# A change to a kernel

A Trainium2 kernel in raw Bass. Each change is traced through the code before it is run; then its result is given, and at the end why.

## The inputs

From the reference program:

~~~python
kernel_name = 'mk_prb_d2_jaxref_r8_6604c0'
~~~

The reference program's inputs, by name, type and shape:

~~~text
L0_attn_x: float32 [16, 512, 128]
L0_attn_W: float32 [128, 128]
L0_attn_k_norm_w: float32 [8]
L0_attn_o_norm_w: float32 [128]
L0_attn_o_norm_b: float32 [128]
L0_attn_eta_raw: float32 [16]
L0_attn_lam_logit: float32 [16]
L0_ffn_w1_w: float32 [512, 128]
L0_ffn_w1_s: float32 [512]
L0_ffn_w2_w: float32 [512, 128]
L0_ffn_w2_s: float32 [512]
L0_ffn_h1_w: float32 [512, 512]
L0_ffn_h1_s: float32 [512]
L0_ffn_h2_w: float32 [512, 512]
L0_ffn_h2_s: float32 [512]
L0_ffn_w3_w: float32 [128, 512]
L0_ffn_w3_s: float32 [128]
L1_attn_Wq: float32 [128, 128]
L1_attn_bq: float32 [128]
L1_attn_Wk: float32 [128, 128]
L1_attn_bk: float32 [128]
L1_attn_Wv: float32 [128, 128]
L1_attn_bv: float32 [128]
L1_attn_Wo: float32 [128, 128]
L1_attn_bo: float32 [128]
L1_attn_gamma: float32 [16]
L1_ffn_W: float32 [128, 128]
L1_ffn_b: float32 [128]
L1_ffn_V_r: float32 [128, 32]
L1_ffn_C: float32 [128, 32]
~~~

## The kernel

This version passes the check below. Parts that the changes do not touch are left out, as marked.

~~~python
import concourse.bass as bass
from concourse import mybir
from contextlib import ExitStack
F32 = mybir.dt.float32
F32R = mybir.dt.float32r
I32 = mybir.dt.int32
ALU = mybir.AluOpType
ACT = mybir.ActivationFunctionType
AX = mybir.AxisListType
B, L, D = 16, 512, 128
H, DH = 16, 8
HID = 512
P = 128
NT = L // P
NB = HID // P
RANK = 32
# ... lines 17 to 23 stand in the diff
W1, W2, H1, H2, W3 = 0, NB, 2 * NB, 2 * NB + NB * NB, 2 * NB + 2 * NB * NB
NW = W3 + NB
def build(nc, io, out):
    scr = {}
    for name in ("xnT", "P", "K", "R", "fac", "W", "ffnT"):
        rows = B + 1 if name in ("xnT", "ffnT") else B
        scr[name] = nc.dram_tensor("scratch_" + name, [rows, P, L], F32).ap()
    with ExitStack() as ctx:
        c = constants(nc, ctx)
        setup(nc, io, c)
# ... lines 34 to 38 left out
def constants(nc, ctx):
    c = Tiles()
    def sb(name, shape, dt=F32):
        return ctx.enter_context(nc.sbuf_tensor(name, shape, dt))
    c.ident = sb("ident", [P, P])
    c.head_ones = sb("head_ones", [P, P])
    c.tri = sb("tri", [P, P])
    c.w_hi = sb("w_hi", [P, NW, P], F32R)
    c.w_lo = sb("w_lo", [P, NW, P], F32R)
    c.ws_t = sb("ws_t", [P, P])
# ... lines 49 to 55 left out
    c.knw = sb("knw", [P, 1])
    c.gate = sb("gate", [P, 1])
    c.pfac = sb("pfac", [P, BLK])
    c.kfac = sb("kfac", [P, BLK])
# ... lines 60 to 65 left out
    c.eps_rms = sb("eps_rms", [P, 1])
    c.flag = sb("flag", [1, 1], I32)
    return c
def setup(nc, io, c):
    ctx = ExitStack()
    with ctx:
        def sb(name, shape, dt=F32):
            return ctx.enter_context(nc.sbuf_tensor(name, shape, dt))
        def sem(name):
            return ctx.enter_context(nc.semaphore(name))
# ... lines 76 to 81 left out
        par = sb("par", [P, 4])
# ... lines 83 to 86 left out
        peaks = sb("peaks", [P, NW // NB])
        peak = sb("peak", [P, 1])
        ftmp = sb("ftmp", [1, 2])
        ps = [ctx.enter_context(nc.psum_tensor(f"ps_set{i}", [P, 4, P], F32)) for i in range(2)]
        ps_s = ctx.enter_context(nc.psum_tensor("ps_small", [P, 4, P], F32))
        ps_d = ctx.enter_context(nc.psum_tensor("ps_dec", [P, 4, P], F32))
# ... lines 93 to 96 left out
        hi_done = sem("s_hi")
        lo_done = sem("s_lo")
# ... lines 99 to 111 left out
        NG = len(groups)
        loads = []
        def add(dst, src):
            loads.append((dst, src))
# ... lines 116 to 120 left out
        for n, name in enumerate(("L0_attn_W", "L1_attn_Wq", "L1_attn_Wk", "L1_attn_Wv", "L1_attn_Wo", "L1_ffn_W")):
            add(nats[:, n, :], io[name])
        add(natr[:, 0, :], io["L1_ffn_V_r"])
        add(natr[:, 1, :], io["L1_ffn_C"])
        for dst, name in ((c.s1, "L0_ffn_w1_s"), (c.s2, "L0_ffn_w2_s"), (c.t1, "L0_ffn_h1_s"), (c.t2, "L0_ffn_h2_s")):
            add(dst[:, :], io[name].rearrange("(o p) -> p o", p=P))
        add(c.s3[:, :], io["L0_ffn_w3_s"].rearrange("(p o) -> p o", o=1))
        for n, name in enumerate(("L1_attn_bq", "L1_attn_bk", "L1_attn_bv")):
            add(c.b_second[:, n * P:(n + 1) * P], io[name].partition_broadcast(P))
        add(c.b_second[:, 3 * P:4 * P], io["L1_attn_bo"].partition_broadcast(P))
# ... lines 131 to 143 stand in the diff
            def _(sp):
                for dst, src in loads[0::2]:
                    sp.dma_start(dst, src).then_inc(loaded, 16)
            @block.gpsimd
            def _(pool):
                pool.memset(c.ident[:, :], 0.0).then_inc(pool_chain, 1)
                pool.memset(c.head_ones[:, :], 1.0).then_inc(pool_chain, 1)
                pool.memset(c.tri[:, :], 1.0).then_inc(pool_chain, 1)
                pool.memset(c.eps_ln[:, :], LN_EPS)
                pool.memset(c.eps_rms[:, :], F32_EPS).then_inc(pool_chain, 1)
# ... lines 154 to 159 left out
                pool.affine_select(out=heads, in_=heads, compare_op=ALU.is_ge, fill=0.0,
                                   base=0, pattern=[[-DH, H], [0, DH]], channel_multiplier=1).then_inc(pool_chain, 1)
                pool.wait_ge(pool_chain, 5)
                pool.affine_select(out=heads, in_=heads, compare_op=ALU.is_ge, fill=0.0,
                                   base=DH - 1, pattern=[[DH, H], [0, DH]], channel_multiplier=-1).then_inc(const_done, 1)
            @block.tensor
            def _(pe):
                pe.wait_ge(const_done, 1)
                pe.wait_ge(loaded, NL)
                for g, blocks in enumerate(groups):
                    if g >= 2:
                        pe.wait_ge(lo_done, g - 1)
                    for n, b in enumerate(blocks):
                        last = nc.tensor.transpose(ps[g % 2][:, n, :], b, c.ident[:, :])
                    last.then_inc(tr_done, 1)
                for n in range(4):
                    last = nc.tensor.transpose(ps_s[:, n, :], nats[:, n, :], c.ident[:, :])
                last.then_inc(small_tr, 1)
# ... lines 178 to 180 left out
                nc.tensor.transpose(ps_s[0:RANK, 2, :], natr[:, 1, :], c.ident[:, :]).then_inc(small_tr, 1)
# ... lines 182 to 185 left out
                for n in range(NT):
                    last = nc.tensor.transpose(ps_d[:, n, :], dec_t[:, n * P:(n + 1) * P], c.ident[:, :])
# ... lines 188 to 192 left out
            def _(act):
# ... lines 194 to 199 left out
                for g in range(NG):
                    act.wait_ge(tr_done, g + 1)
                    act.activation(c.w_hi[:, NB * g:NB * g + NB, :], ps[g % 2][:, :, :], ACT.Copy).then_inc(hi_done, 1)
                act.wait_ge(small_tr, 1)
                act.activation(c.ws_t[:, :], ps_s[:, 0, :], ACT.Copy).then_inc(small_cp, 1)
                act.activation(c.w_second[:, 0:3 * P].rearrange("p (n k) -> p n k", n=3), ps_s[:, 1:4, :], ACT.Copy).then_inc(small_cp, 1)
                act.wait_ge(small_tr, 2)
                act.activation(c.wo_t[:, :], ps_s[:, 0, :], ACT.Copy).then_inc(small_cp, 1)
                act.activation(vr_t[:, :, :], ps_s[0:RANK, 1:3, :], ACT.Copy).then_inc(small_cp, 1)
# ... lines 209 to 213 left out
            def _(dve):
                chain = [0]
                def link(ins):
                    chain[0] += 1
                    ins.then_inc(vec, 1)
                    dve.wait_ge(vec, chain[0])
# ... lines 220 to 226 left out
                link(dve.tensor_scalar(work[:, 7:8], work[:, 3:4], -1.0, 1.0, ALU.mult, ALU.add))
                link(dve.tensor_tensor(work[:, 8:9], work[:, 7:8], work[:, 1:2], ALU.mult))
                link(dve.tensor_scalar(c.gate[:, :], work[:, 8:9], 1.0 / DH, None, ALU.mult))
                link(dve.memset(c.kfac[:, 3:4], 1.0))
                link(dve.tensor_scalar(c.pfac[:, 0:1], c.gate[:, :], work[:, 3:4], None, ALU.mult))
                for i in range(1, BLK):
                    link(dve.tensor_scalar(c.pfac[:, i:i + 1], c.pfac[:, i - 1:i], work[:, 3:4], None, ALU.mult))
                    link(dve.tensor_scalar(c.kfac[:, 3 - i:4 - i], c.kfac[:, 4 - i:5 - i], work[:, 3:4], None, ALU.mult))
                link(dve.tensor_tensor(work[:, 9:10], work[:, 4:5], work[:, 4:5], ALU.mult))
                link(dve.tensor_tensor(c.lam4[:, :], work[:, 9:10], work[:, 9:10], ALU.mult))
# ... lines 237 to 476 stand in the diff
    BPS = L // BLK // SLOTS
    BSEG = SEG // BLK
    SPS = BSEG // BPS
    NSEG = L // SEG
    with ctx:
        def sb(name, shape, dt=F32):
            return ctx.enter_context(nc.sbuf_tensor(name, shape, dt))
        def sem(name):
            return ctx.enter_context(nc.semaphore(name))
# ... lines 486 to 515 left out
        x_in = sem("f_x_in")
# ... lines 517 to 528 left out
        with nc.Block() as block:
            @block.sync
            def _(sp):
                def load(seg, u):
                    sp.wait_ge(seg_done, seg + 1)
                    for tile, name in ((seg_p, "P"), (seg_k, "K"), (seg_r, "R")):
                        for g in range(G):
                            sp.dma_start(tile[u][:, g, :, :], over_groups(name)[:, g, :, bass.ds(seg * SEG, SEG)]
                                         ).then_inc(seg_in[u], 16)
                def store(seg, u):
                    sp.wait_ge(seg_done, seg + 3)
                    for g in range(G):
                        sp.dma_start(over_groups("W")[:, g, :, bass.ds(seg * SEG, SEG)], seg_w[u][:, g, :, :]
                                     ).then_inc(w_out[u], 16)
# ... lines 543 to 553 left out
            def _(dve):
# ... lines 555 to 560 left out
                with dve.Fori(0, NSEG // 2) as it:
                    for u in range(2):
                        dve.wait_ge(seg_in[u], it * (48 * G) + 48 * G)
                        dve.wait_ge(w_out[u], it * (16 * G) + 16 * G)
                        for b in range(BSEG):
                            blk = it * (2 * BSEG) + (u * BSEG + b)
                            t = slice(b * BLK, b * BLK + BLK)
                            par = b % 2
# ... lines 569 to 733 left out
            def _(pe):
# ... lines 735 to 761 left out
                def first(slot, o):
# ... lines 763 to 771 left out
                pe.sem_inc(hl_ok, NB)
                pe.wait_ge(ready, 1)
                with pe.Fori(0, SLOTS) as slot:
                    gates(slot, 0)
                    gates(slot, 1)
                    second(slot, 0)
                    second(slot, 1)
                    gates(slot, 2)
                    gates(slot, 3)
                    second(slot, 2)
                    second(slot, 3)
                    for o in range(NB):
                        first(slot, o)
                    output(slot)
# ... lines 786 to 804 stand in the diff
    HEADS = H // 2
    with ctx:
        def sb(name, shape):
            return ctx.enter_context(nc.sbuf_tensor("l1_" + name, shape, F32))
        def pb(name):
            return ctx.enter_context(nc.psum_tensor("l1_" + name, [P, NT, P], F32))
        def sem(name):
            return ctx.enter_context(nc.semaphore("l1_" + name))
        def two(name, shape):
            return [sb(name + "0", shape), sb(name + "1", shape)]
        tile = [P, NT, P]
        x_in, f_in = two("x_in", tile), two("f_in", [P, L])
        w_in, fac_in = two("w_in", [P, L]), two("fac_in", [P, L])
        y_t = sb("y_t", [P, L])
        stats = sb("stats", [P, NT, 6])
# ... lines 820 to 823 left out
        yn, yw, xf, xn = sb("yn", tile), sb("yw", tile), sb("xf", tile), sb("xn", tile)
        x1 = two("x1", tile)
        x1b = two("x1b", tile)
        xnT = sb("xnT", tile)
# ... lines 828 to 836 left out
        ps_y, ps_x, ps_q, ps_o, ps_m, ps_kv = pb("ps_y"), pb("ps_x"), pb("ps_q"), pb("ps_o"), pb("ps_m"), pb("ps_kv")
        ps_s = ctx.enter_context(nc.psum_tensor("l1_ps_s", [P, 2, HW], F32))
        in_ok = [sem("in_ok0"), sem("in_ok1")]
        y_ok, y_tr, f_tr = sem("y_ok"), sem("y_tr"), sem("f_tr")
        stat, aggregating, st1, st2 = sem("stat"), sem("aggregating"), sem("st1"), sem("st2")
# ... lines 842 to 844 left out
        xn_ok, x_tr, xT_ok = sem("xn_ok"), sem("x_tr"), sem("xT_ok")
        qkv_mm, qkv_ok, qd_ok, q_tr, qT_ok = sem("qkv_mm"), sem("qkv_ok"), sem("qd_ok"), sem("q_tr"), sem("qT_ok")
        kv_ok, tri_mm, qs_ok, o_ok = sem("kv_ok"), sem("tri_mm"), sem("qs_ok"), sem("o_ok")
        past_mm, past_ok, o_mm, oT_ok = sem("past_mm"), sem("past_ok"), sem("o_mm"), sem("oT_ok")
        out_mm, res_ok, stored = sem("out_mm"), sem("res_ok"), sem("stored")
        def walk(engine, step):
            def outside(k):
                step(*[Sequence(None, k + d) if 0 <= k + d < B else None for d in (-1, 0, 1, 2)])
            for k in (-2, -1, 0):
                outside(k)
            with engine.Fori(0, B // 2 - 2) as turn:
                for k in (1, 2):
# ... lines 857 to 865 stand in the diff
                def load(l):
                    by_token = io["L0_attn_x"][l.row(), :, :].rearrange("b (t p) d -> p (b t) d", p=P)
                    sp.dma_start(w_in[l.slot][:, :], scr["W"][l.row(), :, :].rearrange("b p t -> p (b t)")).then_inc(in_ok[l.slot], 16)
                    sp.dma_start(fac_in[l.slot][:, :], scr["fac"][l.row(), :, :].rearrange("b p t -> p (b t)")).then_inc(in_ok[l.slot], 16)
                    sp.dma_start(f_in[l.slot][:, :], scr["ffnT"][l.row(1), :, :].rearrange("b p t -> p (b t)")).then_inc(in_ok[l.slot], 16)
                    sp.dma_start(x_in[l.slot][:, :, :], by_token).then_inc(in_ok[l.slot], 16)
                load(Sequence(None, 0))
                load(Sequence(None, 1))
                with sp.Fori(0, B // 2 - 1) as turn:
                    for off in range(2):
                        sp.wait_ge(xf_ok, Sequence(turn, off).count(1, 1))
                        load(Sequence(turn, off + 2))
            @block.gpsimd
            def _(pool):
                def outputs(l):
                    pool.wait_ge(in_ok[l.slot], l.loads())
                    pool.wait_ge(y_tr, l.count(1, 1))
                    pool.tensor_tensor(y_t[:, :], w_in[l.slot][:, :], fac_in[l.slot][:, :], ALU.mult).then_inc(y_ok, 1)
                def weighted(l):
                    pool.wait_ge(yn_ok, l.count(1, 2))
                    pool.tensor_tensor(yw[:, :, :], yn[:, :, :], c.ow[:, :].unsqueeze(1).to_broadcast(tile), ALU.mult).then_inc(yw_ok, 1)
                def residual(l):
                    pool.wait_ge(xf_ok, l.count(1, 1))
                    pool.wait_ge(xn_ok, l.count(1, 1))
                    pool.wait_ge(yw_ok, l.count(1, 2))
                    pool.tensor_tensor(x1[l.slot][:, :, :], yw[:, :, :], xf[:, :, :], ALU.add).then_inc(x1_ok, 1)
                def straight(n):
# ... lines 893 to 895 left out
                    pool.tensor_tensor(x1b[n.slot][:, :, :], x1[n.slot][:, :, :], qkv[n.slot][:, :, 3 * P:4 * P], ALU.add).then_inc(x1b_ok, 1)
                def decayed(m, t):
                    pool.wait_ge(qkv_ok, m.count(NT, t + 2))
                    pool.tensor_tensor(qd[m.slot][:, t, :], qkv[m.slot][:, t, 0:P], c.dec[:, t, :], ALU.mult).then_inc(qd_ok, 1)
# ... lines 900 to 906 left out
                def step(f, n, m, l):
                    at(l, outputs)
                    at(n, outer, 2)
                    at(n, outer, 3)
                    at(n, straight)
                    at(l, weighted)
                    at(m, outer, 0)
                    at(l, residual)
                    at(m, decayed, 0)
                    at(m, decayed, 1)
                    at(m, outer, 1)
                    at(m, decayed, 2)
                    at(m, decayed, 3)
# ... lines 920 to 923 left out
            def _(act):
# ... lines 925 to 927 left out
                def norm1(l):
                    act.wait_ge(nm1_ok, l.count(1, 1))
                    act.wait_ge(yw_ok, l.count(1, 1))
                    for t in range(NT):
                        ins = act.activation(yn[:, t, :], ps_y[:, t, :], ACT.Identity, scale=rs1[:, t:t + 1], bias=nm1[:, t:t + 1])
# ... lines 933 to 936 left out
                def norm2(m):
                    act.wait_ge(nm2_ok, m.count(1, 1))
                    act.wait_ge(x_tr, m.count(1, 1))
                    for t in range(NT):
                        ins = act.activation(xn[:, t, :], x1[m.slot][:, t, :], ACT.Identity, scale=rs2[:, t:t + 1], bias=nm2[:, t:t + 1])
                    ins.then_inc(xn_ok, 1)
                def normed(m):
                    act.wait_ge(x_tr, m.count(1, 2))
                    act.wait_ge(qkv_mm, m.count(NT, 1))
                    act.activation(xnT[:, :, :], ps_x[:, :, :], ACT.Copy).then_inc(xT_ok, 1)
# ... lines 947 to 953 left out
                def store(f):
                    act.wait_ge(res_ok, f.count(1, 3))
                    act.dma_start(out[f.row(), :, :].rearrange("b (t p) d -> p (b t) d", p=P), res[:, :, :]).then_inc(stored, 16)
                def step(f, n, m, l):
                    at(m, norm2)
                    at(m, normed)
                    at(l, root1)
                    at(f, attended)
                    at(l, norm1)
                    at(l, root2)
                    at(f, store)
                    at(n, queries)
# ... lines 966 to 974 left out
                def statistics(l, src, mv, done, links):
                    for t in range(NT):
                        ins = dve.bn_stats(out=stats[:, t, :], in_=src[:, t, :])
                    ins.then_inc(stat, 1)
                    dve.wait_ge(stat, l.count(2, links))
                    dve.sem_inc(aggregating, 1)
                    for t in range(NT):
                        ins = dve.bn_aggr(out=mv[:, t, :], in_=stats[:, t:t + 1, :])
                    ins.then_inc(done, 1)
# ... lines 984 to 1028 left out
                def step(f, n, m, l):
                    at(m, scale2)
                    at(n, scores, 0)
                    at(n, state, 0)
                    at(l, stats1)
                    at(n, scores, 1)
                    at(n, state, 1)
                    at(m, project, 0)
                    at(l, scale1)
                    at(n, scores, 2)
                    at(n, state, 2)
                    at(l, branches)
                    at(m, project, 1)
                    at(n, scores, 3)
                    at(m, project, 2)
                    at(f, result)
                    at(l, stats2)
                    at(m, project, 3)
# ... lines 1047 to 1065 left out
                def normed(m):
                    pe.wait_ge(xn_ok, m.count(1, 3))
                    pe.wait_ge(xf_ok, m.count(1, 1))
                    for t in range(NT):
                        ins = nc.tensor.transpose(ps_x[:, t, :], xn[:, t, :], c.ident[:, :])
                    ins.then_inc(x_tr, 1)
# ... lines 1072 to 1143 left out
    arrays, io = {}, {}
# ... lines 1145 to 1147 left out
        io[name] = nc.dram_tensor(f"in_{name}_dram", a.shape, _mybir.dt.from_np(a.dtype), kind="ExternalInput").ap()
# ... lines 1149 to 1152 left out
~~~

## The check

Each version is built for the chip and then run in the instruction-level simulator with its race detector on. The run must end, and the outputs must be finite and agree with the reference within bounds. A version can fail by a data race, a semaphore race, a deadlock, NaN or inf, wrong values, a read of memory that it has not written, or a refusal by the build. The simulator fills memory that was never written with NaN and refuses most reads of bytes that still belong to an earlier tile. The race detector takes semaphore waits and drains, with what follows from them, as order. Queue order serves between TensorE's matmuls and transposes, except in the row-tile case below; on another engine it does not order a compute instruction's write after an earlier compute instruction's read, whatever the distance. It also counts as data races, when nothing orders them, two engines on one PSUM bank and 32-partition quadrant, reads included; two matmuls from different row tiles of one tiling mode into one bank and quadrant; and two Pool instructions in which different Q7 cores both read or both write the same 16 partitions, the cores being counted from each operand's start partition. A wait on an engine's compute instruction covers its earlier compute instructions. Most reads of SBUF or PSUM bytes last written under another tensor's name are refused, padding included.

## Change 1, to the kernel above

~~~diff
--- before.py
+++ after.py
@@ -17,7 +17,6 @@
 G = B * H // P
 BG = B // G
 BLK = 4
-PAIRS = BLK * (BLK - 1) // 2
 SEG = 64
 LN_EPS = 1e-5
 F32_EPS = 1.1920928955078125e-07
@@ -131,13 +130,10 @@
         add(bf[:, :], io["L1_ffn_b"].partition_broadcast(P))
         add(c.ow[:, :], io["L0_attn_o_norm_w"].partition_broadcast(P))
         add(c.ob[:, :], io["L0_attn_o_norm_b"].rearrange("(p o) -> p o", o=1))
-        by_head = lambda name: io[name].rearrange("(h o) -> h o", o=1)
-        for d in range(DH):
-            for n, name in enumerate(("L0_attn_lam_logit", "L0_attn_eta_raw", "L1_attn_gamma")):
-                add(par[d:P:DH, n:n + 1], by_head(name))
-            add(par[d * H:(d + 1) * H, 3:4], by_head("L0_attn_lam_logit"))
-        for h in range(H):
-            add(c.knw[h * DH:(h + 1) * DH, 0:1], io["L0_attn_k_norm_w"].rearrange("(d o) -> d o", o=1))
+        for n, name in enumerate(("L0_attn_lam_logit", "L0_attn_eta_raw", "L1_attn_gamma")):
+            add(par[:, n:n + 1], io[name].unsqueeze(1).to_broadcast([H, DH]))
+        add(par[:, 3:4], io["L0_attn_lam_logit"].unsqueeze(0).to_broadcast([BG, H]))
+        add(c.knw[:, :], io["L0_attn_k_norm_w"].unsqueeze(0).to_broadcast([H, DH]))
         NL = 16 * len(loads)
         with nc.allow_non_contiguous_dma(reason='a few hundred words of scales and per-head factors'), nc.Block() as block:
             @block.sync
@@ -237,240 +233,347 @@
                 dve.tensor_tensor_scan(dec_t[:, 1:L], par[:, 2:3].to_broadcast([P, L - 1]), ones[:, 0:L - 1], 1.0,
                                        ALU.mult, ALU.mult).then_inc(dec_ready, 1)
                 link(dve.tensor_tensor(c.b_second[:, 3 * P:4 * P], c.b_second[:, 3 * P:4 * P], bf[:, :], ALU.add))
+                def largest(g):
+                    return dve.tensor_reduce(peaks[:, g:g + 1], c.w_lo[:, NB * g:NB * g + NB, :].bitcast(F32), AX.XY, ALU.max,
+                                             apply_absolute_value=True)
                 for g in range(NG):
                     dve.wait_ge(hi_done, g + 1)
                     lo = c.w_lo[:, NB * g:NB * g + NB, :]
                     ins = dve.tensor_tensor(lo, ps[g % 2][:, :, :], c.w_hi[:, NB * g:NB * g + NB, :].bitcast(F32), ALU.subtract)
                     ins.then_inc(lo_done, 1)
-                    dve.wait_ge(lo_done, g + 1)
-                    link(dve.tensor_reduce(peaks[:, g:g + 1], lo.bitcast(F32), AX.XY, ALU.max, apply_absolute_value=True))
+                    if g > 0:
+                        largest(g - 1)
+                dve.wait_ge(lo_done, NG)
+                link(largest(NG - 1))
                 dve.tensor_reduce(peak[:, :], peaks[:, :], AX.X, ALU.max).then_inc(peak_done, 1)
                 dve.wait_ge(peak_tr, 1)
                 link(dve.tensor_reduce(ftmp[:, 0:1], ps[0][0:1, 0, :], AX.X, ALU.max))
                 link(dve.tensor_scalar(ftmp[:, 1:2], ftmp[:, 0:1], 0.0, None, ALU.is_gt))
                 dve.tensor_copy(c.flag[:, :], ftmp[:, 1:2])
+class Sequence:
+    def __init__(self, turn, off):
+        self.turn, self.off, self.slot = turn, off, off % 2
+    def count(self, each, more):
+        if self.turn is None:
+            return self.off * each + more
+        return self.turn * (2 * each) + (self.off * each + more)
+    def loads(self):
+        if self.turn is None:
+            return 64 * (self.off // 2 + 1)
+        return self.turn * 64 + 64 * (self.off // 2 + 1)
+    def stores(self):
+        if self.turn is None:
+            return 16 * (self.off // 2 + 1)
+        return self.turn * 16 + 16 * (self.off // 2 + 1)
+    def row(self, more=0):
+        return bass.ds(self.count(1, more), 1)
+def at(s, stage, *more):
+    if s is not None:
+        stage(s, *more)
 def prepare(nc, io, scr, c):
     ctx = ExitStack()
+    NBLK = L // BLK
+    SWEEPS = 2 * (BLK - 1)
     with ctx:
         def sb(name, shape, dt=F32):
-            return ctx.enter_context(nc.sbuf_tensor(name, shape, dt))
+            return ctx.enter_context(nc.sbuf_tensor("p_" + name, shape, dt))
         def sem(name):
-            return ctx.enter_context(nc.semaphore(name))
-        x_in = sb("p_x", [P, 2, NT, P])
-        stats = sb("p_stats", [P, NT, 6])
-        mv = sb("p_mv", [P, NT, 2])
-        std = sb("p_std", [P, NT])
-        rstd = sb("p_rstd", [P, NT])
-        xn = sb("p_xn", [P, NT, P])
-        xnT = sb("p_xnT", [P, L])
-        sq = sb("p_sq", [P, L])
-        rms = sb("p_rms", [P, L])
-        rrms = sb("p_rrms", [P, L])
-        kT = sb("p_kT", [P, L])
-        k2 = sb("p_k2", [P, L])
-        fac = sb("p_fac", [P, L])
-        kout = sb("p_kout", [P, L])
-        prod = sb("p_prod", [P, PAIRS, L // BLK])
-        coup = sb("p_coup", [P, PAIRS, L // BLK])
-        rp = sb("p_rp", [P, 2, L])
-        tmp_r = sb("p_tmp_r", [P, 3, L // BLK])
-        tmp_p = sb("p_tmp_p", [P, 3, L // BLK])
-        ps_x = ctx.enter_context(nc.psum_tensor("p_ps_x", [P, L], F32))
-        ps_s = ctx.enter_context(nc.psum_tensor("p_ps_s", [P, L], F32))
-        ps_q = ctx.enter_context(nc.psum_tensor("p_ps_q", [P, L], F32))
-        ps_k = ctx.enter_context(nc.psum_tensor("p_ps_k", [P, L], F32))
-        ps_n = ctx.enter_context(nc.psum_tensor("p_ps_n", [P, 8, L // BLK], F32))
-        x_ready = [sem(f"p_x_ready{u}") for u in range(2)]
-        x_free = sem("p_x_free")
-        stat = sem("p_stat")
-        aggregating = sem("p_aggregating")
-        std_ok = sem("p_std")
-        xn_ok = sem("p_xn")
-        x_tr = sem("p_x_tr")
-        xT_ok = sem("p_xT")
-        sq_ok = sem("p_sq")
-        s_mm = sem("p_s_mm")
-        q_mm = sem("p_q_mm")
-        rms_ok = sem("p_rms")
-        rr_ok = sem("p_rr")
-        k_ok = sem("p_k")
-        k2_ok = sem("p_k2")
-        k_mm = sem("p_k_mm")
-        fac_ok = sem("p_fac")
-        prod_ok = sem("p_prod")
-        n_mm = sem("p_n_mm")
-        coup_ok = sem("p_coup")
-        coup_free = sem("p_coup_free")
-        r_in = sem("p_r_in")
-        p_in = sem("p_p_in")
-        kout_ok = sem("p_kout")
-        r_step = sem("p_r_step")
-        p_step = sem("p_p_step")
-        st_x = sem("p_st_x")
-        st_f = sem("p_st_f")
-        st_k = sem("p_st_k")
-        st_r = sem("p_st_r")
-        st_p = sem("p_st_p")
+            return ctx.enter_context(nc.semaphore("p_" + name))
+        def two(name, shape):
+            return [sb(name + "0", shape), sb(name + "1", shape)]
+        def two_sems(name):
+            return [sem(name + "0"), sem(name + "1")]
+        def pb(name):
+            return ctx.enter_context(nc.psum_tensor("p_" + name, [P, NT, P], F32))
+        tile = [P, NT, P]
+        x_in = two("x", tile)
+        stats = sb("stats", [P, NT, 6])
+        mv = sb("mv", [P, NT, 2])
+        std, rstd, nm = sb("std", [P, NT]), sb("rstd", [P, NT]), sb("nm", [P, NT])
+        xn = two("xn", tile)
+        sq = sb("sq", tile)
+        ssq, rms, rrms = sb("ssq", [P, NT * H]), sb("rms", [P, NT * H]), sb("rrms", [P, NT * H])
+        keys_t = sb("keys", tile)
+        xnT, kT = two("xnT", [P, L]), two("kT", [P, L])
+        k2 = sb("k2", [P, L])
+        fac, kout = two("fac", [P, L]), two("kout", [P, L])
+        prod = sb("prod", [P, BLK - 1, BLK - 1, NBLK])
+        coup = two("coup", [P, BLK - 1, BLK - 1, NBLK])
+        rr, pp = two("rr", [P, L]), two("pp", [P, L])
+        tmp_r, tmp_p = sb("tmp_r", [P, BLK - 1, NBLK]), sb("tmp_p", [P, BLK - 1, NBLK])
+        ps_x, ps_k, ps_s, ps_f = pb("ps_x"), pb("ps_k"), pb("ps_s"), pb("ps_f")
+        ps_n = [pb(f"ps_n{d}") for d in range(1, BLK)]
+        x_ready = two_sems("x_ready")
+        stat, aggregating, stat_ok, std_ok, rstd_ok, nm_ok = (sem("stat"), sem("aggregating"), sem("stat_ok"), sem("std_ok"),
+                                                              sem("rstd_ok"), sem("nm_ok"))
+        xn_ok, sq_ok, ssq_ok, rms_ok, rrms_ok, keys_ok = (sem("xn_ok"), sem("sq_ok"), sem("ssq_ok"), sem("rms_ok"),
+                                                          sem("rrms_ok"), sem("keys_ok"))
+        x_tr, k_tr, xT_ok, kT_ok = sem("x_tr"), sem("k_tr"), sem("xT_ok"), sem("kT_ok")
+        s_mm, r_in = sem("s_mm"), sem("r_in")
+        k2_ok, f_mm, fac_ok = sem("k2_ok"), sem("f_mm"), sem("fac_ok")
+        prod_ok, n_mm, coup_ok = sem("prod_ok"), sem("n_mm"), sem("coup_ok")
+        p_in, kout_ok = sem("p_in"), sem("kout_ok")
+        r_step, p_step = sem("r_step"), sem("p_step")
+        st_x, st_f, st_k, st_r, st_p = (two_sems("st_x"), two_sems("st_f"), two_sems("st_k"), two_sems("st_r"),
+                                        two_sems("st_p"))
         def by_pos(ap):
             return ap.rearrange("p (b i) -> p i b", i=BLK)
-        def later(i0, ap):
-            return by_pos(ap)[:, i0:BLK, :]
-        def bcast(ap, n):
-            return ap.to_broadcast([P, n, L // BLK])
-        first = [0, 3, 5]
-        def sweep(eng, ap, tmp, step, it):
-            at = 0
-            for j in range(BLK - 1):
-                n = BLK - 1 - j
-                if at:
-                    eng.wait_ge(step, it * 6 + at)
-                eng.tensor_tensor(tmp[:, 0:n, :], coup[:, first[j]:first[j] + n, :],
-                                  bcast(by_pos(ap)[:, j:j + 1, :], n), ALU.mult).then_inc(step, 1)
-                at += 1
-                eng.wait_ge(step, it * 6 + at)
-                last = eng.tensor_tensor(later(j + 1, ap), later(j + 1, ap), tmp[:, 0:n, :], ALU.add)
-                last.then_inc(step, 1)
-                at += 1
+        def sweep(eng, n, ap, tmp, step, j):
+            rest = BLK - 1 - j
+            if j > 0:
+                eng.wait_ge(step, n.count(SWEEPS, 2 * SWEEPS + 2 * j))
+            eng.tensor_tensor(tmp[:, 0:rest, :], coup[n.slot][:, 0:rest, j, :],
+                              by_pos(ap)[:, j:j + 1, :].to_broadcast([P, rest, NBLK]), ALU.mult).then_inc(step, 1)
+            eng.wait_ge(step, n.count(SWEEPS, 2 * SWEEPS + 2 * j + 1))
+            later = by_pos(ap)[:, j + 1:BLK, :]
+            eng.tensor_tensor(later, later, tmp[:, 0:rest, :], ALU.add).then_inc(step, 1)
+        def walk(engine, step):
+            def outside(k):
+                step(*[Sequence(None, k + d) if 0 <= k + d < B else None for d in range(3)])
+            for k in (-2, -1):
+                outside(k)
+            with engine.Fori(0, B // 2 - 1) as turn:
+                for k in (0, 1):
+                    step(*[Sequence(turn, k + d) for d in range(3)])
+            for k in (B - 2, B - 1):
+                outside(k)
         with nc.Block() as block:
             @block.sync
             def _(sp):
-                def load(n, u):
-                    sp.wait_ge(x_free, n + 1)
-                    sp.dma_start(x_in[:, u, :, :],
-                                 io["L0_attn_x"][bass.ds(n, 1), :, :].rearrange("b (t p) d -> p (b t) d", p=P)
-                                 ).then_inc(x_ready[u], 16)
-                def store(n, again=False):
+                def load(s):
+                    if s.turn is not None or s.off >= 2:
+                        sp.wait_ge(xn_ok, s.count(1, -1))
+                    sp.dma_start(x_in[s.slot][:, :, :], io["L0_attn_x"][s.row(), :, :].rearrange("b (t p) d -> p (b t) d", p=P)
+                                 ).then_inc(x_ready[s.slot], 16)
+                def store(n):
                     def put(name, tile, done):
-                        sp.dma_start(scr[name][bass.ds(n, 1), :, :].rearrange("b p t -> p (b t)"), tile).then_inc(done, 16)
-                    sp.wait_ge(xT_ok, n + 1)
-                    put("xnT", xnT[:, :], st_x)
-                    if again:
-                        sp.dma_start(scr["xnT"][B, :, :], xnT[:, :]).then_inc(st_x, 16)
-                    sp.wait_ge(kout_ok, n + 1)
-                    put("K", kout[:, :], st_k)
-                    sp.wait_ge(fac_ok, n + 1)
-                    put("fac", fac[:, :], st_f)
-                    sp.wait_ge(r_step, n * 6 + 6)
-                    put("R", rp[:, 1, :], st_r)
-                    sp.wait_ge(p_step, n * 6 + 6)
-                    put("P", rp[:, 0, :], st_p)
-                load(0, 0)
-                with sp.Fori(0, B // 2 - 1) as half:
+                        sp.dma_start(scr[name][n.row(), :, :].rearrange("b p t -> p (b t)"), tile[n.slot][:, :]).then_inc(done[n.slot], 16)
+                    sp.wait_ge(xT_ok, n.count(1, 2))
+                    put("xnT", xnT, st_x)
+                    sp.wait_ge(kout_ok, n.count(1, 3))
+                    put("K", kout, st_k)
+                    sp.wait_ge(fac_ok, n.count(1, 2))
+                    put("fac", fac, st_f)
+                    sp.wait_ge(r_step, n.count(SWEEPS, 3 * SWEEPS))
+                    put("R", rr, st_r)
+                    sp.wait_ge(p_step, n.count(SWEEPS, 3 * SWEEPS))
+                    put("P", pp, st_p)
+                for off in range(3):
+                    load(Sequence(None, off))
+                with sp.Fori(0, B // 2 - 2) as turn:
+                    for off in range(2):
+                        load(Sequence(turn, off + 3))
+                        store(Sequence(turn, off))
+                load(Sequence(None, B - 1))
+                for off in range(B - 4, B):
+                    store(Sequence(None, off))
+                sp.dma_start(scr["xnT"][B, :, :], xnT[(B - 1) % 2][:, :]).then_inc(st_x[(B - 1) % 2], 16)
+                for done in (st_x, st_k, st_f, st_r, st_p):
                     for u in range(2):
-                        load(half * 2 + (u + 1), 1 - u)
-                        store(half * 2 + u)
-                load(B - 1, 1)
-                store(B - 2)
-                store(B - 1, again=True)
-                for done in (st_x, st_k, st_f, st_r, st_p):
-                    sp.wait_ge(done, 16 * B + (32 if done is st_x else 16))
+                        more = 16 if done is st_x and u == (B - 1) % 2 else 0
+                        sp.wait_ge(done[u], 16 * (B // 2) + 16 + more)
             @block.gpsimd
             def _(pool):
-                pool.sem_inc(coup_free, 1)
-                pool.sem_inc(st_k, 16)
-                pool.sem_inc(st_p, 16)
-                with pool.Fori(0, B) as it:
-                    pool.wait_ge(k_ok, it + 1)
-                    pool.wait_ge(st_p, it * 16 + 16)
-                    pool.tensor_tensor(by_pos(rp[:, 0, :]), by_pos(kT[:, :]),
-                                       c.pfac[:, :].unsqueeze(2).to_broadcast([P, BLK, L // BLK]),
-                                       ALU.mult).then_inc(p_in, 1)
-                    pool.wait_ge(st_k, it * 16 + 16)
-                    pool.tensor_tensor(by_pos(kout[:, :]), by_pos(kT[:, :]),
-                                       c.kfac[:, :].unsqueeze(2).to_broadcast([P, BLK, L // BLK]),
-                                       ALU.mult).then_inc(kout_ok, 1)
-                    pool.wait_ge(coup_ok, it * 6 + 6)
-                    pool.wait_ge(p_in, it + 1)
-                    sweep(pool, rp[:, 0, :], tmp_p, p_step, it)
-                    pool.wait_ge(p_step, it * 6 + 6)
-                    pool.sem_inc(coup_free, 1)
+                def scaled(n):
+                    pool.wait_ge(kT_ok, n.count(1, 2))
+                    pool.wait_ge(st_p[n.slot], n.stores())
+                    pool.tensor_tensor(by_pos(pp[n.slot][:, :]), by_pos(kT[n.slot][:, :]),
+                                       c.pfac[:, :].unsqueeze(2).to_broadcast([P, BLK, NBLK]), ALU.mult).then_inc(p_in, 1)
+                def solve(n):
+                    pool.wait_ge(coup_ok, n.count(1, 2))
+                    pool.wait_ge(p_in, n.count(1, 3))
+                    for j in range(BLK - 1):
+                        sweep(pool, n, pp[n.slot][:, :], tmp_p, p_step, j)
+                def step(n, m, l):
+                    at(n, scaled)
+                    at(n, solve)
+                pool.sem_inc(p_in, 2)
+                pool.sem_inc(p_step, 2 * SWEEPS)
+                for u in range(2):
+                    pool.sem_inc(st_p[u], 16)
+                walk(pool, step)
             @block.scalar
             def _(act):
-                act.sem_inc(st_x, 16)
-                act.sem_inc(st_f, 16)
-                act.sem_inc(st_r, 16)
-                with act.Fori(0, B) as it:
-                    act.wait_ge(stat, it * 2 + 2)
+                def root(l):
+                    act.wait_ge(stat_ok, l.count(1, 1))
                     act.activation(std[:, :], mv[:, :, 1], ACT.Sqrt, bias=c.eps_ln[:, :]).then_inc(std_ok, 1)
-                    act.wait_ge(x_tr, it + 1)
-                    act.wait_ge(st_x, it * 16 + 16)
-                    act.activation(xnT[:, :], ps_x[:, :], ACT.Copy).then_inc(xT_ok, 1)
-                    act.activation(sq[:, :], ps_x[:, :], ACT.Square).then_inc(sq_ok, 1)
-                    act.wait_ge(q_mm, it + 1)
-                    act.activation(rms[:, :], ps_q[:, :], ACT.Sqrt, bias=c.eps_rms[:, :], scale=1.0 / DH).then_inc(rms_ok, 1)
-                    act.wait_ge(s_mm, it + 1)
-                    act.wait_ge(st_r, it * 16 + 16)
-                    act.activation(rp[:, 1, :], ps_s[:, :], ACT.Copy).then_inc(r_in, 1)
-                    act.wait_ge(k_ok, it + 1)
-                    act.activation(k2[:, :], kT[:, :], ACT.Square).then_inc(k2_ok, 1)
-                    act.wait_ge(n_mm, it + 1)
-                    act.wait_ge(coup_free, it + 1)
-                    at = 0
-                    for j in range(BLK - 1):
-                        for i in range(j + 1, BLK):
-                            act.activation(coup[:, at, :], ps_n[:, at, :], ACT.Copy,
-                                           scale=c.pfac[:, i - j - 1:i - j]).then_inc(coup_ok, 1)
-                            at += 1
-                    act.wait_ge(k_mm, it + 1)
-                    act.wait_ge(st_f, it * 16 + 16)
-                    act.activation(fac[:, :], ps_k[:, :], ACT.Identity, scale=c.gate[:, :], bias=1.0).then_inc(fac_ok, 1)
+                def norm(l):
+                    act.wait_ge(nm_ok, l.count(1, 1))
+                    act.wait_ge(x_tr, l.count(1, 1))
+                    for t in range(NT):
+                        ins = act.activation(xn[l.slot][:, t, :], x_in[l.slot][:, t, :], ACT.Identity,
+                                             scale=rstd[:, t:t + 1], bias=nm[:, t:t + 1])
+                    ins.then_inc(xn_ok, 1)
+                def square(l):
+                    act.wait_ge(ssq_ok, l.count(1, 1))
+                    act.wait_ge(xn_ok, l.count(1, 1))
+                    act.activation(sq[:, :, :], xn[l.slot][:, :, :], ACT.Square).then_inc(sq_ok, 1)
+                def root_mean(m):
+                    act.wait_ge(ssq_ok, m.count(1, 2))
+                    act.activation(rms[:, :], ssq[:, :], ACT.Sqrt, bias=c.eps_rms[:, :], scale=1.0 / DH).then_inc(rms_ok, 1)
+                def normed(m):
+                    act.wait_ge(st_x[m.slot], m.stores())
+                    act.wait_ge(x_tr, m.count(1, 3))
+                    act.activation(xnT[m.slot][:, :], ps_x[:, :, :].rearrange("p a b -> p (a b)"), ACT.Copy).then_inc(xT_ok, 1)
+                def keys(m):
+                    act.wait_ge(prod_ok, m.count(1, 1))
+                    act.wait_ge(kout_ok, m.count(1, 1))
+                    act.wait_ge(p_in, m.count(1, 1))
+                    act.wait_ge(k_tr, m.count(1, 2))
+                    act.activation(kT[m.slot][:, :], ps_k[:, :, :].rearrange("p a b -> p (a b)"), ACT.Copy, scale=c.knw[:, :]).then_inc(kT_ok, 1)
+                def static(m):
+                    act.wait_ge(st_r[m.slot], m.stores())
+                    act.wait_ge(s_mm, m.count(1, 1))
+                    act.activation(rr[m.slot][:, :], ps_s[:, :, :].rearrange("p a b -> p (a b)"), ACT.Copy).then_inc(r_in, 1)
+                def key_squares(n):
+                    act.wait_ge(kT_ok, n.count(1, 2))
+                    act.activation(k2[:, :], kT[n.slot][:, :], ACT.Square).then_inc(k2_ok, 1)
+                def couplings(n):
+                    act.wait_ge(r_step, n.count(SWEEPS, SWEEPS))
+                    act.wait_ge(p_step, n.count(SWEEPS, SWEEPS))
+                    act.wait_ge(n_mm, n.count(1, 2))
+                    for d in range(1, BLK):
+                        ins = act.activation(coup[n.slot][:, d - 1, 0:BLK - d, :], ps_n[d - 1][:, 0:BLK - d, :], ACT.Copy,
+                                             scale=c.pfac[:, d - 1:d])
+                    ins.then_inc(coup_ok, 1)
+                def factors(n):
+                    act.wait_ge(st_f[n.slot], n.stores())
+                    act.wait_ge(f_mm, n.count(1, 1))
+                    act.activation(fac[n.slot][:, :], ps_f[:, :, :].rearrange("p a b -> p (a b)"), ACT.Identity,
+                                   scale=c.gate[:, :], bias=1.0).then_inc(fac_ok, 1)
+                def step(n, m, l):
+                    at(n, key_squares)
+                    at(m, normed)
+                    at(m, root_mean)
+                    at(l, root)
+                    at(n, couplings)
+                    at(n, factors)
+                    at(l, norm)
+                    at(m, keys)
+                    at(l, square)
+                    at(m, static)
+                act.sem_inc(xT_ok, 1)
+                act.sem_inc(kT_ok, 1)
+                act.sem_inc(r_in, 1)
+                act.sem_inc(coup_ok, 1)
+                act.sem_inc(fac_ok, 1)
+                for u in range(2):
+                    act.sem_inc(st_x[u], 16)
+                    act.sem_inc(st_f[u], 16)
+                    act.sem_inc(st_r[u], 16)
+                walk(act, step)
             @block.vector
             def _(dve):
-                dve.sem_inc(x_free, 2)
-                with dve.Fori(0, B // 2) as half:
-                    for u in range(2):
-                        it = half * 2 + u
-                        dve.wait_ge(x_ready[u], half * 16 + 16)
-                        for t in range(NT):
-                            last = dve.bn_stats(stats[:, t, :], x_in[:, u, t, :])
-                        last.then_inc(stat, 1)
-                        dve.wait_ge(stat, it * 2 + 1)
-                        dve.sem_inc(aggregating, 1)
-                        for t in range(NT):
-                            last = dve.bn_aggr(mv[:, t, :], stats[:, t, :])
-                        last.then_inc(stat, 1)
-                        dve.wait_ge(std_ok, it + 1)
-                        dve.reciprocal(rstd[:, :], std[:, :]).then_inc(rr_ok, 1)
-                        dve.wait_ge(rr_ok, it * 2 + 1)
-                        for t in range(NT):
-                            last = dve.tensor_scalar(xn[:, t, :], x_in[:, u, t, :], mv[:, t, 0:1], rstd[:, t:t + 1],
-                                                     ALU.subtract, ALU.mult)
-                        last.then_inc(xn_ok, 1)
-                        dve.wait_ge(xn_ok, it + 1)
-                        dve.sem_inc(x_free, 1)
-                        dve.wait_ge(rms_ok, it + 1)
-                        dve.reciprocal(rrms[:, :], rms[:, :]).then_inc(rr_ok, 1)
-                        dve.wait_ge(rr_ok, it * 2 + 2)
-                        dve.wait_ge(xT_ok, it + 1)
-                        dve.scalar_tensor_tensor(out=kT[:, :], in0=xnT[:, :], scalar=c.knw[:, :], in1=rrms[:, :],
-                                                 op0=ALU.mult, op1=ALU.mult).then_inc(k_ok, 1)
-                        dve.wait_ge(k_ok, it + 1)
-                        for j in range(BLK - 1):
-                            n = BLK - 1 - j
-                            last = dve.tensor_tensor(prod[:, first[j]:first[j] + n, :], later(j + 1, kT[:, :]),
-                                                     bcast(by_pos(kT[:, :])[:, j:j + 1, :], n), ALU.mult)
-                        last.then_inc(prod_ok, 1)
-                        dve.wait_ge(coup_ok, it * 6 + 6)
-                        dve.wait_ge(r_in, it + 1)
-                        sweep(dve, rp[:, 1, :], tmp_r, r_step, it)
-                        dve.wait_ge(kout_ok, it + 1)
-                        dve.wait_ge(k2_ok, it + 1)
+                def statistics(l):
+                    dve.wait_ge(x_ready[l.slot], l.stores())
+                    for t in range(NT):
+                        ins = dve.bn_stats(stats[:, t, :], x_in[l.slot][:, t, :])
+                    ins.then_inc(stat, 1)
+                def aggregate(l):
+                    dve.wait_ge(stat, l.count(1, 1))
+                    dve.sem_inc(aggregating, 1)
+                    for t in range(NT):
+                        ins = dve.bn_aggr(mv[:, t, :], stats[:, t, :])
+                    ins.then_inc(stat_ok, 1)
+                def scale(l):
+                    dve.wait_ge(std_ok, l.count(1, 1))
+                    dve.reciprocal(rstd[:, :], std[:, :]).then_inc(rstd_ok, 1)
+                def offset(l):
+                    dve.wait_ge(rstd_ok, l.count(1, 1))
+                    dve.scalar_tensor_tensor(out=nm[:, :], in0=mv[:, :, 0], scalar=-1.0, in1=rstd[:, :],
+                                             op0=ALU.mult, op1=ALU.mult).then_inc(nm_ok, 1)
+                def square_sums(m):
+                    dve.wait_ge(sq_ok, m.count(1, 1))
+                    dve.wait_ge(rms_ok, m.count(1, 1))
+                    dve.tensor_reduce(out=ssq[:, :], in_=sq[:, :, :].rearrange("p t (h k) -> p (t h) k", h=H),
+                                      axis=AX.X, op=ALU.add).then_inc(ssq_ok, 1)
+                def inverse_rms(m):
+                    dve.wait_ge(rms_ok, m.count(1, 2))
+                    dve.reciprocal(rrms[:, :], rms[:, :]).then_inc(rrms_ok, 1)
+                def keys(m):
+                    dve.wait_ge(k_tr, m.count(1, 1))
+                    dve.wait_ge(rrms_ok, m.count(1, 1))
+                    dve.tensor_tensor(keys_t[:, :, :].rearrange("p t (h k) -> p (t h) k", h=H),
+                                      xn[m.slot][:, :, :].rearrange("p t (h k) -> p (t h) k", h=H),
+                                      rrms[:, :].unsqueeze(2).to_broadcast([P, NT * H, DH]), ALU.mult).then_inc(keys_ok, 1)
+                def products(n):
+                    dve.wait_ge(n_mm, n.count(1, 1))
+                    dve.wait_ge(kT_ok, n.count(1, 2))
+                    k = by_pos(kT[n.slot][:, :])
+                    for d in range(1, BLK):
+                        ins = dve.tensor_tensor(prod[:, d - 1, 0:BLK - d, :], k[:, d:BLK, :], k[:, 0:BLK - d, :], ALU.mult)
+                    ins.then_inc(prod_ok, 1)
+                def outgoing(n):
+                    dve.wait_ge(st_k[n.slot], n.stores())
+                    dve.tensor_tensor(by_pos(kout[n.slot][:, :]), by_pos(kT[n.slot][:, :]),
+                                      c.kfac[:, :].unsqueeze(2).to_broadcast([P, BLK, NBLK]), ALU.mult).then_inc(kout_ok, 1)
+                def solve(n, j):
+                    if j == 0:
+                        dve.wait_ge(coup_ok, n.count(1, 2))
+                        dve.wait_ge(r_in, n.count(1, 2))
+                    sweep(dve, n, rr[n.slot][:, :], tmp_r, r_step, j)
+                def step(n, m, l):
+                    at(n, products)
+                    at(m, square_sums)
+                    at(l, statistics)
+                    at(n, outgoing)
+                    at(l, aggregate)
+                    at(m, inverse_rms)
+                    at(l, scale)
+                    at(l, offset)
+                    at(m, keys)
+                    at(n, solve, 0)
+                    at(n, solve, 1)
+                    at(n, solve, 2)
+                dve.sem_inc(rms_ok, 1)
+                dve.sem_inc(ssq_ok, 1)
+                dve.sem_inc(prod_ok, 2)
+                dve.sem_inc(kout_ok, 2)
+                for u in range(2):
+                    dve.sem_inc(st_k[u], 16)
+                dve.sem_inc(r_step, 2 * SWEEPS)
+                walk(dve, step)
             @block.tensor
             def _(pe):
-                with pe.Fori(0, B) as it:
-                    pe.wait_ge(xn_ok, it + 1)
-                    for t in range(NT):
-                        last = nc.tensor.transpose(ps_x[:, t * P:(t + 1) * P], xn[:, t, :], c.ident[:, :])
-                    last.then_inc(x_tr, 1)
-                    pe.wait_ge(sq_ok, it + 1)
-                    nc.tensor.matmul(ps_q[:, :], c.head_ones[:, :], sq[:, :], start=True, stop=True).then_inc(q_mm, 1)
-                    pe.wait_ge(xT_ok, it + 1)
-                    nc.tensor.matmul(ps_s[:, :], c.ws_t[:, :], xnT[:, :], start=True, stop=True).then_inc(s_mm, 1)
-                    pe.wait_ge(prod_ok, it + 1)
-                    nc.tensor.matmul(ps_n[:, 0:4, :], c.head_ones[:, :], prod[:, 0:4, :], start=True, stop=True)
-                    nc.tensor.matmul(ps_n[:, 4:6, :], c.head_ones[:, :], prod[:, 4:6, :], start=True, stop=True).then_inc(n_mm, 1)
-                    pe.wait_ge(k2_ok, it + 1)
-                    nc.tensor.matmul(ps_k[:, :], c.head_ones[:, :], k2[:, :], start=True, stop=True).then_inc(k_mm, 1)
+                def normed(m):
+                    pe.wait_ge(xn_ok, m.count(1, 1))
+                    pe.wait_ge(xT_ok, m.count(1, 1))
+                    for t in range(NT):
+                        ins = nc.tensor.transpose(ps_x[:, t, :], xn[m.slot][:, t, :], c.ident[:, :])
+                    ins.then_inc(x_tr, 1)
+                def keys(m):
+                    pe.wait_ge(keys_ok, m.count(1, 1))
+                    pe.wait_ge(kT_ok, m.count(1, 1))
+                    for t in range(NT):
+                        ins = nc.tensor.transpose(ps_k[:, t, :], keys_t[:, t, :], c.ident[:, :])
+                    ins.then_inc(k_tr, 1)
+                def static(m):
+                    pe.wait_ge(xT_ok, m.count(1, 2))
+                    pe.wait_ge(r_in, m.count(1, 1))
+                    nc.tensor.matmul(ps_s[:, :, :].rearrange("p a b -> p (a b)"), c.ws_t[:, :], xnT[m.slot][:, :],
+                                     start=True, stop=True).then_inc(s_mm, 1)
+                def couplings(n):
+                    pe.wait_ge(prod_ok, n.count(1, 3))
+                    pe.wait_ge(coup_ok, n.count(1, 1))
+                    for d in range(1, BLK):
+                        ins = nc.tensor.matmul(ps_n[d - 1][:, 0:BLK - d, :], c.head_ones[:, :], prod[:, d - 1, 0:BLK - d, :],
+                                               start=True, stop=True)
+                    ins.then_inc(n_mm, 1)
+                def factors(n):
+                    pe.wait_ge(k2_ok, n.count(1, 1))
+                    pe.wait_ge(fac_ok, n.count(1, 1))
+                    nc.tensor.matmul(ps_f[:, :, :].rearrange("p a b -> p (a b)"), c.head_ones[:, :], k2[:, :],
+                                     start=True, stop=True).then_inc(f_mm, 1)
+                def step(n, m, l):
+                    at(m, normed)
+                    at(n, couplings)
+                    at(n, factors)
+                    at(m, keys)
+                    at(m, static)
+                pe.sem_inc(x_tr, 2)
+                pe.sem_inc(k_tr, 1)
+                pe.sem_inc(n_mm, 1)
+                walk(pe, step)
 def recur_and_feed_forward(nc, io, scr, c):
     ctx = ExitStack()
     SLOTS = B
@@ -786,19 +889,6 @@
                 for o in range(NB):
                     second(SLOTS, o)
                 output(SLOTS)
-class Sequence:
-    def __init__(self, turn, off):
-        self.turn, self.off, self.slot = turn, off, off % 2
-    def count(self, each, more):
-        if self.turn is None:
-            return self.off * each + more
-        return self.turn * (2 * each) + (self.off * each + more)
-    def loads(self):
-        if self.turn is None:
-            return 64 * (self.off // 2 + 1)
-        return self.turn * 64 + 64 * (self.off // 2 + 1)
-    def row(self, more=0):
-        return bass.ds(self.count(1, more), 1)
 def second_layer(nc, io, scr, c, out):
     ctx = ExitStack()
     HW = DH * DH * H // 2
@@ -857,9 +947,6 @@
                     step(*[Sequence(turn, k + d) for d in (-1, 0, 1, 2)])
             for k in range(B - 3, B + 1):
                 outside(k)
-        def at(s, stage, *more):
-            if s is not None:
-                stage(s, *more)
         with nc.Block() as block:
             @block.sync
             def _(sp):
~~~

### Trace

1. The hunks, in the diff's order.
 - `PAIRS` is removed.
 - The small loads into `par` and `c.knw` become five broadcast DMAs.
 - In setup, `largest(g)` runs one group late, and the `lo_done` wait moves behind the loop.
 - `Sequence` gains `stores` and moves up with `at`.
 - `prepare` is rewritten as a three-stage pipeline over 16 sequences, with two-slot buffers, seven PSUM tensors and about 40 semaphores.
 - The later copies of `Sequence` and `at` go.

2. Small loads. G = 16*16/128 = 2 and BG = 8. `par[:, n:n + 1]` has 128 elements, and `[H, DH]` = [16, 8] also has 128. Row-major, partition 8h+d receives element h, as before. Column 3 uses [8, 16], so partition 16d+h receives h. `c.knw` receives element d at 8h+d. A [128,1] destination meets a 2-D source of equal size; the printed lines do not show whether the builder compares shapes or sizes, so some risk remains. `NL` follows `len(loads)`. The source repeats, which the Trainium skill (DMA: Bandwidth & Descriptors) allows.

3. Peaks. At g = 1 the Vector queue holds subtract 0, subtract 1, `largest(0)`. Does anything order `largest(0)` behind the write of group 0? `hi_done` >= 2 depends on `tr_done` 2, and PE waits for `lo_done` only from g = 2, at `g - 1`. At g = 5, `hi_done` 6 implies `lo_done` >= 4, that is groups 0 to 3, while `largest(4)` reads group 4. So no semaphore orders the pair; there is one full Vector instruction between them. The Trainium skill (VectorE: DVE Perf Modes) measures the same-engine stale read for consecutive operations and says that one intervening operation removes it. The check's explicit queue-order exclusion is a write after a read, which this is not. The last group has no successor, and `dve.wait_ge(lo_done, NG)` stands there. The linked last reduction covers the earlier `peaks` columns. This place probably closes, with a remainder of doubt.

4. Walk. Arguments are n = k, m = k+1, l = k+2. k = -2 gives l = 0; k = -1 gives m = 0, l = 1; seven turns give k = 0 to 13; then 14 and 15 drain. Every stage meets 0 to 15 once. `count(each, more)` equals s*each + more, and `stores()` equals 16*(s//2 + 1).

5. Loads and stores. `load(2)` waits for `xn_ok` >= 1, so `norm(0)` has read slot 0; bn_stats came before it through `nm_ok`. The loop loads 3 to 14 and stores 0 to 11, then 15 is loaded and 12 to 15 stored. `load(s + 3)` needs `norm(s + 1)`, from step s-1, so it does not wait on `store(s)`. Sequence 15 waits for `st_x[1]` >= 128 = 16 + 7*16. The final wait is 144, or 160 with the extra row. These agree.

6. Statistics chain, step k. Could `bn_aggr(l)` overwrite `mv` while `offset(l-1)` still reads it? `square_sums(m = l-1)` waits for `sq_ok` >= l, which follows `square(l-1)`, `norm(l-1)` and `nm_ok` from that offset. That wait also covers `rstd` and `nm`. `stats` is covered by the `std_ok` wait of the earlier step. Closed.

7. `xn[l.slot]` at l = 2: `x_tr` >= 3 with preset 2 means sequence 0 was transposed. DVE `keys(0)` lies before `offset(2)`, so `nm_ok` covers it; `square(0)` is covered because DVE waited for `sq_ok`. `sq`: `ssq_ok` >= l+1 with preset 1 means sums through l-1 are done. `rms` and `ssq` cross by `ssq_ok` m+2 and `rms_ok` m+1. `rrms` against `keys(m-1)`: `products(n = m-1)` waited for `kT_ok` n+2, downstream of those keys.

8. `kT` at m = 2: `prod_ok` >= 3, `kout_ok` >= 3 and `p_in` >= 3 with presets 2 each mean the readers of sequence 0 finished. ACT's own `key_squares(0)` is covered by its `f_mm` wait in `factors(0)`. `k2` follows by the same wait. `keys_t` has `k_tr` >= m+1.

9. Sweeps, SWEEPS = 6 and preset 12. For n = 0, j = 1 waits for 14, after two increments, then 15. `couplings(2)` waits for 18 on both steps, so sequence 0 released its slot. Does `tmp_r` get overwritten while `solve(n-1)`'s last add reads it? `coup_ok` does not count that add directly, yet it follows `n_mm`, which follows `prod_ok` from `products(n)`, a later Vector instruction than that add. On Pool, `p_in` >= n+3 waits on `scaled(n)`, later than the previous add. Both close. The R store waits for 6n+18, which is complete.

10. PSUM. `ps_x`, `ps_k`, `ps_s`, `ps_f` and three `ps_n` make seven banks of eight. Reuse is guarded by `xT_ok`, `kT_ok`, `r_in`, `fac_ok` and `coup_ok`, each with preset 1. The largest coupling output is 3*128 = 384 columns. Pool touches no PSUM.

11. Progress within a step. ACT's `normed(m)` needs PE `normed(m)`, which is PE's first stage. `root_mean(m)` needs `square_sums(m)`, early on DVE. `root(l)` precedes DVE `scale(l)`. PE `couplings(n)` needs `products(n)`, and ACT `couplings(n)` follows it. PE `keys(m)` needs DVE `keys(m)`, ahead of the solves. ACT `keys(m)` then lets the next step start. No cycle appears. Increments of each semaphore come from one engine after a preset, or from DMAs ordered by earlier waits, apart from the extra `xnT` row's on `st_x[1]`, where the final wait takes the total of 160; `rms_ok` is preset by DVE, and ACT adds only after `ssq_ok` 2.

12. Values. `coup[d-1, e]` holds the head sum of k[e+d]*k[e] times `pfac[d-1]`; the sweep takes element j for targets j+1 to 3, matching the old `i - j - 1` factor. Only written ranges are read. `xn` is x*rstd - mean*rstd. Head sums over eight features match the ones matrix, and `c.knw` is applied per partition after the transpose. SBUF grows moderately; two 22 KiB weight tensors leave ample room.

13. Weighing. No certain fault was found. The riskiest new access is `largest(g - 1)` on `c.w_lo`, ordered only by the intervening subtraction; a data race there would come first if the detector demands a semaphore. The broadcast DMA shape is second. The forecast is a pass.

Verdict before the run: it passes the check (chance of passing: 70 in 100).

### Result

The version failed with a data race.

~~~text
RaceCondition: Single-core race (core 0)
READ(w_lo) without proper synchronization with prior op WRITE(w_lo) which is DVE instruction #22, but this READ is only synchronized with DVE instructions through #21.
Prior Instruction I-255 : DVE TensorTensor wait:S[s_hi]>=1 out=[dt.float32r@w_lo_set:[[5632, 128], [1, 512]]] in=[dt.float32@ps_set0_set:[[512, 128], [1, 512]], dt.float32@w_hi_set:[[5632, 128], [1, 512]]] op=AluOpType.subtract  update:S[s_lo]++1
Current Instruction I-258 : DVE TensorReduce out=[dt.float32@peaks_set:[[11, 128], [1, 1]]] in=[dt.float32@w_lo_set:[[5632, 128], [128, 4], [1, 128]]] op=AluOpType.max axis=AxisListType.XY apply_absolute_value=True 
~~~

## Trying a fix

Steps 3 and 13 name the pair: I-255 (DVE #22, `s_hi` >= 1) is group 0's subtraction, I-258 is `largest(0)`, and order reaches only #21. The intervening subtraction is no completion wait. The deferred read needs `lo_done` >= g, which counts writes through group g - 1.

~~~diff
--- before.py
+++ after.py
@@ -243,4 +243,5 @@
                     ins.then_inc(lo_done, 1)
                     if g > 0:
+                        dve.wait_ge(lo_done, g)
                         largest(g - 1)
                 dve.wait_ge(lo_done, NG)
~~~

Before `largest(g - 1)` the queue has issued g + 1 subtractions, so `lo_done` >= g is always reachable and covers the write being read; the reduction stays one group late. The last group keeps its `NG` wait. No count or space changes. The remaining risk is a second fault in the rewritten `prepare`, which the run had not reached; its printed read-after-write pairs have waits, and its presets and final counts agree on recounting. Chance of passing: 84 in 100.

The patched version passed the check.

The run confirms that `dve.wait_ge(lo_done, g)` removes the reported race and that the rewritten `prepare` passes the same check; the patched version was not run on a chip. The wait cures the fault. It counts the write being read and leaves the newer subtraction free, so `largest` still runs one group late. It gives up only the freedom to issue the reduction before subtraction g - 1 completes. The printed lines show no other place to mend.

## Why change 1 failed

The deciding rule stands in the check: only waits and drains, with what follows from them, are order, and queue order serves between TensorE's matmuls and transposes, except in the row-tile case. Vector queue order therefore does not order this read after its write. Before the change, `dve.wait_ge(lo_done, g + 1)` stood before each reduction and protected it.

On a chip, the VectorE page of the Trainium skill measured such a stale read only between consecutive operations, and says one intervening Vector operation removes it. Subtract 1 intervenes, so harm is unlikely; this shape was not run on a chip.

The trace in hindsight. Step 3 went wrong. It found the pair, stating "So no semaphore orders the pair", then closed it with "This place probably closes, with a remainder of doubt". The assumption was that the intervening subtract serves the check as it serves the chip, and that the exclusion names "a write after a read, which this is not".

The check's positive rule leaves no such gap. The removed `dve.wait_ge(lo_done, g + 1)`, and the `link` around most dependent Vector instructions in setup, showed the same before the run.

Step 13 carries the error: "No certain fault was found", although the pair that step 3 found has no wait or drain to order it, on any schedule.

The broadcast-shape doubt of step 2 was unfounded: those loads stand unchanged in the patched version, which passed.

To carry over. When a wait between a write and a later read on one engine other than TensorE is removed or moved behind a loop, find the wait or drain from which it follows that this very write is complete; an instruction in between may serve the chip but not this detector.
